# A change to a kernel

A Trainium2 kernel in raw Bass. Each change is traced through the code before it is run; then its result is given, and at the end why.

## The inputs

From the reference program:

~~~python
kernel_name = 'mk_adj_resnorm_d2_adj_r2_3a7ebd'
_drawn_inputs = setup_inputs
def setup_inputs(seed: int=0):
    np.random.seed(seed)
    _w = jnp.asarray
    def _rec_inputs():
        import jax
        import jax.numpy as jnp
        _gk = jax.random.key(seed)
        x = 7.22e-05 + 1 * jax.random.normal(jax.random.fold_in(_gk, 1), (16, 512, 128), jnp.float32)
        _a = jax.random.bernoulli(jax.random.fold_in(_gk, 2), 0.03125, (512, 512))
        _a = jnp.logical_or(_a, jnp.swapaxes(_a, -1, -2))
        _a = jnp.logical_or(_a, jnp.eye(512, dtype=bool))
        _af = _a.astype(jnp.float32)
        _af = _af * jax.random.uniform(jax.random.fold_in(_gk, 3), (512, 512), jnp.float32, 0.05, 0.000976562)
        adj = _af
        return (x, adj)
    x, adj = _rec_inputs()
    def _L0_gnn_setup():
        import jax, jax.numpy as jnp
        import numpy as np
        N_STEPS = 8
        SPATIAL_SCALE = 1.0
        key = jax.random.key(seed)
        ks = jax.random.split(key, 6)
        B, N, D = (32, 512, 128)
        x = jax.random.normal(ks[0], (B, N, D), dtype=jnp.float32)
        adj_mx = jax.random.uniform(ks[1], (N, N), dtype=jnp.float32) / N
        alpha_train = jnp.ones((N,), dtype=jnp.float32)
        w = jnp.eye(D, dtype=jnp.float32) + 0.01 * jax.random.normal(ks[2], (D, D), dtype=jnp.float32)
        d = jax.random.uniform(ks[3], (D,), dtype=jnp.float32)
        fc_in_w = jax.random.normal(ks[4], (D, D), dtype=jnp.float32) * (1.0 / np.sqrt(D))
        fc_in_b = jnp.zeros((D,), dtype=jnp.float32)
        return {'x': x, 'adj_mx': adj_mx, 'alpha_train': alpha_train, 'w': w, 'd': d, 'fc_in_w': fc_in_w, 'fc_in_b': fc_in_b, 'vt': 0}
    _L0_gnn_all = _L0_gnn_setup()
    _L0_gnn_in = {k: v for k, v in _L0_gnn_all.items() if k in ('alpha_train', 'w', 'd', 'fc_in_w', 'fc_in_b')}
    del _L0_gnn_all
    def _L1_gnn_setup():
        import jax, jax.numpy as jnp
        import numpy as np
        B, N, IN_DIM, OUT_DIM, H = (2, 2048, 128, 128, 4)
        HEAD_DIM = OUT_DIM // H
        EDGE_P = 0.01
        key = jax.random.key(seed)
        k1, k2, k3 = jax.random.split(key, 3)
        h = jax.random.normal(k1, (B, N, IN_DIM), dtype=jnp.float32)
        W = jax.random.normal(k2, (IN_DIM, 3 * OUT_DIM), dtype=jnp.float32) / np.sqrt(IN_DIM)
        adj = (jax.random.uniform(k3, (N, N)) < EDGE_P).astype(jnp.float32)
        adj = jnp.maximum(adj, jnp.eye(N, dtype=jnp.float32))
        return {'h': h, 'W': W, 'adj': adj}
    _L1_gnn_all = _L1_gnn_setup()
    _L1_gnn_in = {k: v for k, v in _L1_gnn_all.items() if k in ('W',)}
    del _L1_gnn_all
    return {'x': x, 'adj': adj, 'L0_gnn_alpha_train': _L0_gnn_in['alpha_train'], 'L0_gnn_w': _L0_gnn_in['w'], 'L0_gnn_d': _L0_gnn_in['d'], 'L0_gnn_fc_in_w': _L0_gnn_in['fc_in_w'], 'L0_gnn_fc_in_b': _L0_gnn_in['fc_in_b'], 'L1_gnn_W': _L1_gnn_in['W']}
def setup_inputs(seed=0):
    import zlib
    import numpy as np
    out = dict(_drawn_inputs(seed))
    spreads = {'L0_gnn_alpha_train': (1.0, 0.2), 'L0_gnn_fc_in_b': (0.0, 0.1)}
    factors = {}
    for name, (base, spread) in spreads.items():
        noise = np.random.default_rng([zlib.crc32(name.encode()), seed]).standard_normal(out[name].shape)
        drawn = base * np.exp(spread * noise) if base else spread * noise
        out[name] = jnp.asarray(drawn.astype(out[name].dtype))
    for name, factor in factors.items():
        out[name] = (out[name] * factor).astype(out[name].dtype)
    return out
~~~

## The kernel

This version passes the check below. Parts that the changes do not touch are left out, as marked.

~~~python
from contextlib import ExitStack
import concourse.bass as bass
from concourse import mybir
F32 = mybir.dt.float32
F32R = mybir.dt.float32r
ALU = mybir.AluOpType
ACT = mybir.ActivationFunctionType
B, N, D = 16, 512, 128
P = 128
NT = N // P
GB = 2
GD = GB * D
TU = N // GD
UPS = NT // TU
NG = B // GB
STEPS = 8
DT = 1.0 / STEPS
H = 4
HD = D // H
SCALE = HD ** -0.5
EPS = 1e-5
NEG = -1e30
SLOT = D + 2
RS = STEPS + 1
PW = 3
BLK = RS // PW
QUAD = 32
VW = 4 * HD
KS = 3 * HD
IPG = GB
PREP = IPG
ATT = IPG + 1
U_X, U_Z, U_C = 0, GB, PW * GB
U_B = U_C + UPS
UPG = U_B + (BLK - 1) * UPS
EPB = UPG // 2
EVENTS = [
    ("HORNER", 0, 0), ("TR", 0, 0), ("TR", 0, 1), ("S", 1, 0), ("S", 1, 1),
    ("HORNER", 1, 0),
    ("TR", 0, 2), ("TR", 0, 3), ("S", 1, 2), ("S", 1, 3), ("LN1", 0, 0), ("HORNER", 2, 0),
    ("PV", 0, 0), ("TR", 1, 0), ("TR", 1, 1), ("S", 2, 0), ("S", 2, 1), ("X1T", 0, 0), ("HORNER", 3, 0),
    ("Q", 1, 0), ("TR", 1, 2), ("TR", 1, 3), ("S", 2, 2), ("S", 2, 3), ("K", 2, 0), ("HORNER", 4, 0),
    ("PV", 1, 0), ("TR", 2, 0), ("TR", 2, 1), ("S", 3, 0), ("S", 3, 1), ("HORNER", 5, 0),
    ("TR", 2, 2), ("TR", 2, 3), ("S", 3, 2), ("S", 3, 3), ("CB", 0, 0), ("HORNER", 6, 0),
    ("PV", 2, 0), ("TR", 3, 0), ("TR", 3, 1), ("S0", 0, 0), ("S0", 0, 1), ("HORNER", 7, 0),
    ("TR", 3, 2), ("TR", 3, 3), ("S0", 0, 2), ("S0", 0, 3), ("HORNER", 8, 0),
    ("PV", 3, 0), ("V", 3, 0), ("CB", 1, 0), ("LN2", 0, 0),
]
HORNER = [
    [[("XS", 0), ("XS", 1), ("XT", 0), ("XT", 1)], [("Z", 0)], [("Z", 1)], [("Z", 2)], [("Z", 3)],
     [("C", 0)], [("C", 1)], [], [("BC", 0)]],
    [[("BM", 0)], [("BC", 1)], [("BM", 1)], [("BC", 2)], [("BM", 2)], [("BC", 3)], [("BM", 3)], [], []],
]
PREP_KINDS = ("LN1", "X1T", "Q", "K", "V", "S0")
ATT_KINDS = ("TR", "S", "PV", "CB", "LN2")
MPB = 4
def events(j, horner, prep, att):
    for kind, n, i in EVENTS:
        if kind == "HORNER":
            for piece, m in HORNER[j][n] if horner else ():
                yield piece, m, 0
        elif not (kind in PREP_KINDS and not prep or kind in ATT_KINDS and not att):
            yield kind, n, i
def run_iterations(eng, iteration, last_apart=False):
    for j in range(IPG):
        iteration(0, j, True, False, False)
    for j in range(IPG):
        iteration(1, j, True, True, j > 0)
    with eng.Fori(2, NG - last_apart) as g:
        for j in range(IPG):
            iteration(g, j, True, True, True)
    if last_apart:
        for j in range(IPG):
            iteration(NG - 1, j, True, True, True)
    for j in range(IPG):
        iteration(NG, j, False, True, True)
    iteration(NG + 1, 0, False, False, True)
def carry_waits(eng, passed):
    eng.sem_inc(passed, 1)
def gnn_kernel(nc, x, adj, alpha, w, d, fc_w, fc_b, w_qkv, out):
    with ExitStack() as ctx:
        def sb(name, shape, dt=F32):
            return ctx.enter_context(nc.sbuf_tensor(name, shape, dt))
        def sem(name):
            return ctx.enter_context(nc.semaphore(name))
        ident = sb("ident", [P, P])
        decay_ident = sb("decay_ident", [P, P])
        fold = sb("fold", [P, 2 * HD])
        mask = sb("mask", [P, NT, N])
        PTh = sb("PTh", [P, PW, NT, N], F32R)
        PTl = sb("PTl", [P, PW, NT, N], F32R)
        R = sb("R", [P, RS, D])
# ... lines 93 to 95 left out
        spread = sb("spread", [P, D], F32R)
        Wh = sb("Wh", [P, 3 * D], F32R)
        Wl = sb("Wl", [P, 3 * D], F32R)
        w_sb = sb("w_sb", [P, D])
        wT = sb("wT", [P, D])
        wdT = sb("wdT", [P, D])
        Qm = sb("Qm", [P, D])
        W_sb = sb("W_sb", [P, 3 * D])
        dcol = sb("dcol", [P, 1])
        dclip = sb("dclip", [P, 1])
        alph = sb("alph", [P, NT])
        rate = sb("rate", [P, NT])
        nrate = sb("nrate", [P, NT])
        bcols = sb("bcols", [P, BLK, 3 * QUAD])
        xin = sb("xin", [P, GB, NT, D])
        Xh = sb("Xh", [P, GB, NT, D], F32R)
        Xl = sb("Xl", [P, GB, NT, D], F32R)
        zT = sb("zT", [P, PW, GB, N])
        Yh = sb("Yh", [P, 2, NT, GD], F32R)
        Yl = sb("Yl", [P, 2, NT, GD], F32R)
        u = sb("u", [P, NT, GD])
        x1 = sb("x1", [P, NT, D])
        x1res = sb("x1res", [P, NT, D])
        x1Th = sb("x1Th", [P, N], F32R)
        x1Tl = sb("x1Tl", [P, N], F32R)
        qh = sb("qh", [P, N], F32R)
        ql = sb("ql", [P, N], F32R)
        kh = sb("kh", [P, N], F32R)
        kl = sb("kl", [P, N], F32R)
        Qs = sb("Qs", [P, H, N], F32R)
        Ks = sb("Ks", [P, H, N], F32R)
        V = sb("V", [P, NT, H // 2, 2, VW], F32R)
        Sm = sb("Sm", [P, 2, N])
        negmax = sb("negmax", [P, H * NT])
        E = sb("E", [P, 2, NT, N])
        ETh = sb("ETh", [P, NT, N], F32R)
        ETl = sb("ETl", [P, NT, N], F32R)
# ... lines 133 to 135 left out
        att = sb("att", [P, NT, D])
        y = sb("y", [P, NT, D])
        stats = sb("stats", [P, 2, NT, 6])
        mv = sb("mv", [P, 2, NT, 2])
# ... lines 140 to 146 left out
        def bank(name):
            return ctx.enter_context(nc.psum_tensor(name, [P, N], F32))
# ... lines 149 to 151 left out
        psO = bank("psO")
        psM = bank("psM")
        R_BANKS = [psL[0], psL[1], psO]
        P_BANKS = psS + psE
# ... lines 156 to 161 left out
        c_pool = sem("c_pool")
        dve_passed = sem("dve_passed")
        pool_passed = sem("pool_passed")
# ... lines 165 to 186 left out
        x_high = sem("x_high")
        x_split = sem("x_split")
        x1_done = sem("x1_done")
        x1_kept = sem("x1_kept")
        m_mm = sem("m_mm")
        m_hi = sem("m_hi")
        m_ev = sem("m_ev")
# ... lines 194 to 201 left out
        o_ev = sem("o_ev")
        c_mm = sem("c_mm")
        c_ev = sem("c_ev")
        r_done = sem("r_done")
        z_done = sem("z_done")
        y_done = sem("y_done")
        y_out = sem("y_out")
        ln = [sem("ln1"), sem("ln2")]
        root = [sem("root1"), sem("root2")]
        T_FREE = 2
        C_FREE = 1
        Y_FREE = 16
        def f(ap):
            return ap.bitcast(F32)
        def units(n):
            return slice(n * TU, (n + 1) * TU)
        def v_part(bank_ap, e):
            return bank_ap[:, :].rearrange("p (t b e d) -> p t b e d", b=H // 2, e=2, d=HD)[:, :, :, e, :]
        def s_unit(a, h, i):
            return (a * H + h) * NT + i
        x_v = x.rearrange("b (t p) d -> p b t d", p=P)
        out_v = out.rearrange("b (t p) d -> p b t d", p=P)
        block = ctx.enter_context(nc.Block())
        @block.sync
        def _(sp):
            sp.dma_start(w_sb[:, :], w).then_inc(in_w, 16)
            sp.dma_start(dcol[:, :], d.rearrange("(p a) -> p a", a=1)).then_inc(in_w, 16)
            sp.dma_start(alph[:, :], alpha.rearrange("(t p) -> p t", p=P),
                         allow_slow_non_contiguous=True).then_inc(in_alpha, 16)
            sp.dma_start(adj_sb, adj.rearrange("(t p) m -> p t m", p=P)).then_inc(in_adj, 16)
            sp.dma_start(Rst[:, 0, 1, 0:D], fc_w).then_inc(in_fc, 16)
            sp.dma_start(Rst[:, 0, 1, D:D + 1], fc_b.rearrange("(p a) -> p a", a=1)).then_inc(in_fc, 16)
            sp.dma_start(W_sb[:, :], w_qkv).then_inc(in_qkv, 16)
            sp.dma_start(xin[:, :, :, :], x_v[:, 0:GB]).then_inc(xin_in, 16)
            def iteration(g, j, horner, prep, attend):
                it = g * IPG + j
                if horner and j == 0 and not (isinstance(g, int) and g == NG - 1):
                    sp.wait_ge(l0_mm, UPG * g + GB)
                    sp.wait_ge(x_split, (g + 1) * GB)
                    sp.dma_start(xin[:, :, :, :], x_v[:, bass.ds((g + 1) * GB, GB)]).then_inc(xin_in, 16)
                if prep:
                    sp.wait_ge(m_ev, MPB * (it - PREP) + 3)
                    for h in range(H):
                        if attend:
                            sp.wait_ge(s_mm, s_unit(it - ATT, h, NT))
                        rows = slice(h * HD, (h + 1) * HD)
                        for r, (q, k) in enumerate(((qh, kh), (ql, kh), (qh, kl))):
                            at = slice(r * HD, (r + 1) * HD)
                            sp.dma_start(f(Qs[at, h, :]), f(q[rows, :])).then_inc(stacked[h], 16)
                            sp.dma_start(f(Ks[at, h, :]), f(k[rows, :])).then_inc(stacked[h], 16)
                if attend:
                    sp.wait_ge(y_done, it - ATT + 1)
                    sp.dma_start(out_v[:, bass.ds(it - ATT, 1)],
                                 y[:, :, :].rearrange("p (o t) d -> p o t d", o=1)).then_inc(y_out, 16)
            run_iterations(sp, iteration, last_apart=True)
            sp.wait_ge(y_out, 16 * B + Y_FREE)
        @block.gpsimd
        def _(pool):
            nc.gpsimd.memset(ident[:, :], 0.0).then_inc(c_ident, 1)
            pool.wait_ge(c_ident, 1)
            nc.gpsimd.affine_select(out=ident[:, :], in_=ident[:, :], compare_op=ALU.not_equal, fill=1.0,
                                    base=0, pattern=[[-1, P]], channel_multiplier=1).then_inc(c_ident, 1)
            nc.gpsimd.memset(Rst[:, 1, 1:RS + 1, :], 0.0).then_inc(c_pool, 1)
            nc.gpsimd.memset(Rst[:, 0, 2:RS + 1, :], 0.0)
            nc.gpsimd.memset(Rst[:, 0, 1, D + 1:SLOT], 0.0).then_inc(c_pool, 1)
            nc.gpsimd.memset(Rst[:, :, 0, :], 0.0).then_inc(c_pool, 1)
            nc.gpsimd.memset(bcols[:, :, :], 0.0).then_inc(c_pool, 1)
            nc.gpsimd.memset(f(sel[:, :, :]), 0.0).then_inc(c_pool, 1)
            nc.gpsimd.memset(fold[:, :], 0.0).then_inc(c_pool, 1)
            nc.gpsimd.memset(f(spread[:, :]), 1.0 / P).then_inc(c_pool, 1)
            nc.gpsimd.memset(minus_half[:, :], -0.5).then_inc(c_pow, 1)
            pool.wait_ge(c_pow, 1)
            pool.wait_ge(c_pool, 7)
            for i in range(PW):
                nc.gpsimd.memset(f(sel[:, i, :]).rearrange("p (h r) -> p h r", r=QUAD)[:, 0:3, i:RS:PW],
                                 1.0).then_inc(c_pool, 1)
            for t in range(NT):
                pool.wait_ge(p_hi, t + 1)
                nc.gpsimd.tensor_tensor(Pl[:, t, :], P_sb[:, t, :], f(Ph[:, t, :]),
                                        ALU.subtract).then_inc(p_lo, 1)
            for half in range(4):
                cols = slice(half // 2 * HD, (half // 2 + 1) * HD)
                nc.gpsimd.affine_select(out=fold[:, cols], in_=fold[:, cols], compare_op=ALU.not_equal,
                                        fill=1.0, base=-HD * half, pattern=[[-1, HD]],
                                        channel_multiplier=1).then_inc(c_pool, 1)
                pool.wait_ge(c_pool, 11 + half)
            nc.gpsimd.memset(f(V[:, :, :, :, :]), 0.0).then_inc(c_pool, 1)
            def inverse_root(which, count):
                pool.wait_ge(ln[which], 3 * count + 3)
                nc.gpsimd.tensor_tensor(rstd[:, which, :], var[:, which, :], minus_half[:, :],
                                        ALU.pow).then_inc(root[which], 1)
            def iteration(g, j, horner, prep, attend):
                it = g * IPG + j
                if horner and j == 0:
                    for b in range(GB):
                        pool.wait_ge(x_high, g * GB + b + 1)
                        nc.gpsimd.tensor_tensor(Xl[:, b], xin[:, b], f(Xh[:, b]),
                                                ALU.subtract).then_inc(x_split, 1)
                if prep:
                    batch = it - PREP
                    inverse_root(0, batch)
                    pool.wait_ge(x1_done, batch + 1)
                    pool.wait_ge(z_done, batch)
                    carry_waits(pool, pool_passed)
                    nc.gpsimd.tensor_copy(x1res[:, :, :], x1[:, :, :]).then_inc(x1_kept, 1)
                if attend:
                    inverse_root(1, it - ATT)
            run_iterations(pool, iteration)
        @block.scalar
        def _(act):
# ... lines 312 to 316 left out
            def power_high(i, m):
                act.wait_ge(pt_mm, i * NT + m + 1)
                nc.scalar.activation(PTh[:, i, m, :], P_BANKS[m][:, :], ACT.Copy).then_inc(pt_hi, 1)
# ... lines 320 to 338 left out
            def high(bank_ap, dst):
                return nc.scalar.activation(dst, bank_ap, ACT.Copy)
            def exponential(a, h, i, fresh):
                s = s_unit(a, h, i)
                act.wait_ge(s_max, s + 1)
                if not fresh:
                    act.wait_ge(t_lo, s_unit(a, h - 1, 0) + T_FREE)
                nc.scalar.activation(E[:, h % 2, i, :], Sm[:, i % 2, :], ACT.Exp, scale=-1.0,
                                     bias=negmax[:, h * NT + i:h * NT + i + 1],
                                     accum_out=sums[:, h * NT + i:h * NT + i + 1]).then_inc(s_exp, 1)
            def iteration(g, j, horner, prep, attend):
                it = g * IPG + j
                a, p = it - ATT, it - PREP
                for kind, n, i in events(j, horner, prep, attend):
                    if kind == "XS":
                        if n == 0:
                            act.wait_ge(xin_in, 16 * (g + 1))
                        nc.scalar.activation(Xh[:, n], xin[:, n], ACT.Copy).then_inc(x_high, 1)
                    elif kind in ("XT", "Z"):
                        act.wait_ge(l0_mm, UPG * g + (U_Z if kind == "Z" else U_X) + n + 1)
                        power = 0 if kind == "XT" else n // GB + 1
                        nc.scalar.activation(zT[:, power, n % GB, :], psL[n % 2][:, :],
                                             ACT.Copy).then_inc(l0_ev[n % 2], 1)
                    elif kind == "C":
                        act.wait_ge(l0_mm, UPG * g + U_C + n + 1)
                        high(psL[n % 2][:, :], Yh[:, 0, units(n), :]).then_inc(l0_hi, 1)
                    elif kind == "BM":
                        act.wait_ge(l0_mm, UPG * g + U_B + n + 1)
                        if n < (BLK - 2) * UPS:
                            high(psL[n % 2][:, :], Yh[:, 1, units(n), :]).then_inc(l0_hi, 1)
                        else:
                            if not isinstance(g, int) or g > 0:
                                act.wait_ge(x1_done, g * GB)
                            nc.scalar.activation(u[:, units(n % UPS), :], psL[n % 2][:, :],
                                                 ACT.Copy).then_inc(l0_ev[n % 2], 1)
                    elif kind in ("X1T", "Q", "K", "V"):
                        act.wait_ge(m_mm, MPB * p + n + 1)
                        if kind == "V":
                            for e in range(2):
                                ins = high(v_part(psM, e), V[:, :, :, e, 2 * HD * e:2 * HD * e + HD])
                            ins.then_inc(m_hi, 1)
                            continue
                        if kind == "Q":
                            for h in range(H):
                                act.wait_ge(stacked[h], 6 * 16 * p)
                        dst = {"X1T": x1Th, "Q": qh, "K": kh}[kind]
                        high(psM[:, :], dst[:, :]).then_inc(m_hi, 1)
                    elif kind == "S":
                        exponential(a, n, i, False)
                    elif kind == "S0":
                        exponential(p, 0, i, not attend)
                    elif kind == "TR":
                        act.wait_ge(t_mm, s_unit(a, n, i) + 1)
                        high(psE[i % 2][:, :], ETh[:, i, :]).then_inc(t_hi, 1)
                    elif kind == "PV" and n % 2 == 1:
                        act.wait_ge(o_mm, a * 2 + n // 2 + 1)
                        nc.scalar.activation(oT[:, n // 2, :], psO[:, :], ACT.Copy).then_inc(o_ev, 1)
            run_iterations(act, iteration)
        @block.tensor
        def _(pe):
            mm = nc.tensor.matmul
            def repeated(ap, times):
                return bass.AP(ap.tensor, ap.offset, [list(ap.ap[0]), [0, times], list(ap.ap[-1])])
# ... lines 402 to 406 left out
            def recurrence(t):
                pe.wait_ge(rec_ev, t + 1)
                for c in range(t // 3 + 1):
                    k0, k1 = 3 * c, min(3 * c + 3, t + 1)
                    last = mm(R_BANKS[c][:, 0:(k1 - k0) * SLOT], Qm[:, :],
                              Rst[:, t % 2, 1 + k0:1 + k1, :], start=True, stop=True)
                last.then_inc(rec_mm, 1)
# ... lines 414 to 464 left out
            def next_unit(g, index):
                if not isinstance(g, int) or g > 0 or index >= 2:
                    pe.wait_ge(l0_ev[index % 2], EPB * g + index // 2)
# ... lines 468 to 502 left out
            def scores(a, h, i, fresh):
                s = s_unit(a, h, i)
                if i == 0:
                    pe.wait_ge(stacked[h], 6 * 16 * (a + 1))
                if not fresh or i >= 2:
                    pe.wait_ge(s_max, s - 1)
                mm(psS[i % 2][:, :], Qs[0:KS, h, i * P:(i + 1) * P], Ks[0:KS, h, :],
                   start=True, stop=True).then_inc(s_mm, 1)
            def iteration(g, j, horner, prep, attend):
                it = g * IPG + j
                a, p = it - ATT, it - PREP
                for kind, n, i in events(j, horner, prep, attend):
                    if kind in ("X1T", "Q", "K", "V"):
                        pe.wait_ge(m_ev, MPB * p + n)
                    if kind == "XT":
# ... lines 518 to 535 left out
                    elif kind == "X1T":
                        pe.wait_ge(x1_done, p + 1)
                        for t in range(NT):
                            last = nc.tensor.transpose(psM[:, t * P:(t + 1) * P], x1[:, t, :], ident[:, :])
                        last.then_inc(m_mm, 1)
                    elif kind in ("Q", "K"):
                        cols = slice(0, D) if kind == "Q" else slice(D, 2 * D)
                        mm(psM[:, :], Wh[:, cols], x1Th[:, :], start=True, stop=False)
                        mm(psM[:, :], Wh[:, cols], x1Tl[:, :], start=False, stop=False)
                        mm(psM[:, :], Wl[:, cols], x1Th[:, :], start=False, stop=True).then_inc(m_mm, 1)
                    elif kind == "V":
                        cols = slice(2 * D, 3 * D)
# ... lines 548 to 566 left out
                    elif kind == "PV":
                        pe.wait_ge(t_lo, s_unit(a, n, NT) + T_FREE)
                        if n % 2 == 0:
                            pe.wait_ge(c_ev, a * 2 + n // 2 + C_FREE)
                        if n == 0:
                            pe.wait_ge(m_ev, MPB * (a + 1))
                        for t in range(NT):
                            for part in (ETh, ETl):
                                last = mm(psO[:, :], V[:, t, n // 2, n % 2, :], part[:, t, :],
                                          start=(n % 2 == 0 and t == 0 and part is ETh),
                                          stop=(n % 2 == 1 and t == NT - 1 and part is ETl))
                        if n % 2 == 1:
                            last.then_inc(o_mm, 1)
                    elif kind == "CB":
                        pe.wait_ge(o_ev, a * 2 + n + 1)
                        for t in range(NT):
                            last = mm(psO[:, t * 2 * HD:(t + 1) * 2 * HD], oT[:, n, t * P:(t + 1) * P],
                                      fold[:, :], start=True, stop=True)
                        last.then_inc(c_mm, 1)
            run_iterations(pe, iteration)
        @block.vector
        def _(dve):
            V_ = nc.vector
# ... lines 590 to 609 left out
            def recurrence(t):
                old, new = t % 2, (t + 1) % 2
                dve.wait_ge(rec_mm, t + 1)
                dve.wait_ge(rec_ev, t + 1)
                for c in range(t // 3 + 1):
                    k0, k1 = 3 * c, min(3 * c + 3, t + 1)
                    V_.tensor_tensor(Rst[:, new, 1 + k0:1 + k1, :],
                                     R_BANKS[c][:, 0:(k1 - k0) * SLOT].rearrange("p (k s) -> p k s", s=SLOT),
                                     Rst[:, old, k0:k1, :], ALU.add)
                V_.tensor_copy(Rst[:, new, 2 + t, :], Rst[:, old, 1 + t, :]).then_inc(rec_ev, 1)
            def power_low(i, m):
                dve.wait_ge(pt_hi, i * NT + m + 1)
                V_.tensor_tensor(PTl[:, i, m, :], P_BANKS[m][:, :], f(PTh[:, i, m, :]),
                                 ALU.subtract).then_inc(pt_lo, 1)
# ... lines 624 to 637 left out
            for m in range(NT):
                power_low(1, m)
                recurrence(4 + m)
            dve.wait_ge(c_pool, 4)
            dve.wait_ge(rec_ev, STEPS + 1)
            last_r = Rst[:, STEPS % 2]
            for h in range(3):
                k_cols = bass.AP(bcols, h * QUAD, [list(bcols[:, 0, 0:1].ap[0]), [3 * QUAD + PW, BLK], [1, PW]])
                ins = V_.tensor_copy(k_cols, last_r[:, 1:1 + RS, D].rearrange("p (q i) -> p q i", i=PW))
            ins.then_inc(bias_in, 1)
            V_.tensor_tensor(last_r[:, 1, 0:D], last_r[:, 1, 0:D], ident[:, :], ALU.add).then_inc(bias_in, 1)
            power_low(2, 0)
            dve.wait_ge(bias_hi, 1)
            V_.tensor_tensor(rb[2 * QUAD:3 * QUAD, :, :], psM[2 * QUAD:3 * QUAD, 0:BLK * D].rearrange(
                "p (q d) -> p q d", d=D), f(rb[2 * QUAD:3 * QUAD, :, :]), ALU.subtract).then_inc(bias_lo, 1)
            power_low(2, 1)
            dve.wait_ge(bias_hi, 2)
# ... lines 655 to 664 left out
            V_.memset(rec[:, :], 0.0).then_inc(t_lo, T_FREE)
            V_.memset(y[:, :, :], 0.0).then_inc(y_out, Y_FREE)
            V_.memset(negmax[:, :], 0.0).then_inc(c_ev, C_FREE)
            def low(bank_ap, hi, dst):
                return V_.tensor_tensor(dst, bank_ap, f(hi), ALU.subtract)
            def layernorm(which, count, src, dst, before_write):
                s = ln[which]
                for t in range(NT):
                    ins = V_.bn_stats(stats[:, which, t, :], src(t))
                ins.then_inc(s, 1)
                dve.wait_ge(s, 3 * count + 1)
                carry_waits(dve, dve_passed)
                for t in range(NT):
                    ins = V_.bn_aggr(mv[:, which, t, :], stats[:, which, t, :])
                ins.then_inc(s, 1)
                dve.wait_ge(s, 3 * count + 2)
                V_.tensor_scalar(var[:, which, :], mv[:, which, :, 1], EPS, None, ALU.add).then_inc(s, 1)
                dve.wait_ge(root[which], count + 1)
                before_write()
                for t in range(NT):
                    ins = V_.tensor_scalar(dst[:, t, :], src(t), mv[:, which, t, 0:1],
                                           rstd[:, which, t:t + 1], ALU.subtract, ALU.mult)
                return ins
            def maximum(a, h, i, fresh):
                s = s_unit(a, h, i)
                at = h * NT + i
                dve.wait_ge(s_mm, s + 1)
                if not fresh or i >= 2:
                    dve.wait_ge(s_exp, s - 1)
                carry_waits(dve, dve_passed)
                V_.tensor_tensor_reduce(out=Sm[:, i % 2, :], in0=psS[i % 2][:, :], in1=mask[:, i, :],
                                        scale=-SCALE, scalar=3e38, op0=ALU.add, op1=ALU.min,
                                        accum_out=negmax[:, at:at + 1]).then_inc(s_max, 1)
            def iteration(g, j, horner, prep, attend):
                it = g * IPG + j
                a, p = it - ATT, it - PREP
                for kind, n, i in events(j, horner, prep, attend):
                    if kind == "C" or kind == "BM" and n < (BLK - 2) * UPS:
                        number = n if kind == "C" else UPS + n
                        dve.wait_ge(l0_hi, (BLK - 1) * UPS * g + number + 1)
                        low(psL[n % 2][:, :], Yh[:, number // UPS, units(n), :],
                            Yl[:, number // UPS, units(n), :]).then_inc(l0_ev[n % 2], 1)
                    elif kind == "LN1":
                        for bank_ev in l0_ev:
                            dve.wait_ge(bank_ev, EPB * g)
                        def x1_free():
                            dve.wait_ge(x1_kept, p)
                        layernorm(0, p, lambda t: u[:, t, j * D:(j + 1) * D], x1, x1_free).then_inc(x1_done, 1)
                    elif kind in ("X1T", "Q", "K", "V"):
                        dve.wait_ge(m_hi, MPB * p + n + 1)
                        if kind == "V":
                            for e in range(2):
                                ins = low(v_part(psM, e), V[:, :, :, e, 2 * HD * e:2 * HD * e + HD],
                                          V[:, :, :, e, 2 * HD * e + HD:2 * HD * (e + 1)])
                            ins.then_inc(m_ev, 1)
                        else:
                            h_, l_ = {"X1T": (x1Th, x1Tl), "Q": (qh, ql), "K": (kh, kl)}[kind]
                            low(psM[:, :], h_[:, :], l_[:, :]).then_inc(m_ev, 1)
                    elif kind == "S":
                        maximum(a, n, i, False)
                    elif kind == "S0":
                        maximum(p, 0, i, not attend)
                    elif kind == "TR":
                        dve.wait_ge(t_hi, s_unit(a, n, i) + 1)
                        low(psE[i % 2][:, :], ETh[:, i, :], ETl[:, i, :]).then_inc(t_lo, 1)
                    elif kind == "CB":
                        dve.wait_ge(c_mm, a * 2 + n + 1)
                        V_.reciprocal(rec[:, :], sums[:, n * 2 * NT:(n + 1) * 2 * NT]).then_inc(r_done, 1)
                        dve.wait_ge(r_done, 6 + a * 2 + n + 1)
                        r_b = bass.AP(rec, 0, [list(rec[:, :].ap[0]), [1, NT], [NT, 2], [0, HD]])
                        V_.tensor_tensor(
                            att[:, :, n * 2 * HD:(n + 1) * 2 * HD].rearrange("p t (e d) -> p t e d", e=2),
                            psO[:, 0:NT * 2 * HD].rearrange("p (t e d) -> p t e d", e=2, d=HD), r_b,
                            ALU.mult).then_inc(c_ev, 1)
                    elif kind == "LN2":
                        dve.wait_ge(c_ev, a * 2 + 2 + C_FREE)
                        dve.wait_ge(x1_kept, a + 1)
                        V_.tensor_tensor(att[:, :, :], att[:, :, :], x1res[:, :, :], ALU.add).then_inc(z_done, 1)
                        dve.wait_ge(z_done, a + 1)
                        def y_free():
                            dve.wait_ge(y_out, 16 * a + Y_FREE)
                        layernorm(1, a, lambda t: att[:, t, :], y, y_free).then_inc(y_done, 1)
            run_iterations(dve, iteration)
_INS = ["x", "adj", "L0_gnn_alpha_train", "L0_gnn_w", "L0_gnn_d", "L0_gnn_fc_in_w", "L0_gnn_fc_in_b", "L1_gnn_W"]
def kernel(**inputs):
    import numpy as _np
    import concourse.bacc as _bacc
    from concourse import mybir as _mybir
    from concourse.bass_utils import run_bass_kernel_spmd as _run
    nc = _bacc.Bacc("TRN2", target_bir_lowering=False, num_devices=1)
    arrays, args = {}, []
    for name in _INS:
        a = _np.ascontiguousarray(inputs[name])
        arrays[f"in_{name}_dram"] = a
        args.append(nc.dram_tensor(f"in_{name}_dram", a.shape, _mybir.dt.from_np(a.dtype), kind="ExternalInput").ap())
    args.append(nc.dram_tensor("out_0_dram", (B, N, D), _mybir.dt.float32, kind="ExternalOutput").ap())
    gnn_kernel(nc, *args)
    r = _run(nc, [arrays], core_ids=[0])
    return r.results[0]["out_0_dram"]
~~~

## The check

Each version is built for the chip and then run in the instruction-level simulator with its race detector on. The run must end, and the outputs must be finite and agree with the reference within bounds. A version can fail by a data race, a semaphore race, a deadlock, NaN or inf, wrong values, a read of memory that it has not written, or a refusal by the build. The simulator fills memory that was never written with NaN and refuses most reads of bytes that still belong to an earlier tile.

## Change 1, to the kernel above

~~~diff
--- before.py
+++ after.py
@@ -30,51 +30,60 @@
 IPG = GB
 PREP = IPG
 ATT = IPG + 1
+END = IPG + 2
 U_X, U_Z, U_C = 0, GB, PW * GB
 U_B = U_C + UPS
 UPG = U_B + (BLK - 1) * UPS
 EPB = UPG // 2
 EVENTS = [
-    ("HORNER", 0, 0), ("TR", 0, 0), ("TR", 0, 1), ("S", 1, 0), ("S", 1, 1),
+    ("HORNER", 0, 0), ("TR", 0, 0), ("TR", 0, 1), ("S", 1, 0), ("S", 1, 1), ("LN1A", 0, 0),
     ("HORNER", 1, 0),
-    ("TR", 0, 2), ("TR", 0, 3), ("S", 1, 2), ("S", 1, 3), ("LN1", 0, 0), ("HORNER", 2, 0),
-    ("PV", 0, 0), ("TR", 1, 0), ("TR", 1, 1), ("S", 2, 0), ("S", 2, 1), ("X1T", 0, 0), ("HORNER", 3, 0),
-    ("Q", 1, 0), ("TR", 1, 2), ("TR", 1, 3), ("S", 2, 2), ("S", 2, 3), ("K", 2, 0), ("HORNER", 4, 0),
-    ("PV", 1, 0), ("TR", 2, 0), ("TR", 2, 1), ("S", 3, 0), ("S", 3, 1), ("HORNER", 5, 0),
-    ("TR", 2, 2), ("TR", 2, 3), ("S", 3, 2), ("S", 3, 3), ("CB", 0, 0), ("HORNER", 6, 0),
-    ("PV", 2, 0), ("TR", 3, 0), ("TR", 3, 1), ("S0", 0, 0), ("S0", 0, 1), ("HORNER", 7, 0),
-    ("TR", 3, 2), ("TR", 3, 3), ("S0", 0, 2), ("S0", 0, 3), ("HORNER", 8, 0),
-    ("PV", 3, 0), ("V", 3, 0), ("CB", 1, 0), ("LN2", 0, 0),
+    ("TR", 0, 2), ("TR", 0, 3), ("S", 1, 2), ("S", 1, 3), ("CBF", 1, 0), ("LN2A", 0, 0), ("LN1B", 0, 0),
+    ("HORNER", 2, 0), ("PV", 0, 0),
+    ("TR", 1, 0), ("TR", 1, 1), ("S", 2, 0), ("S", 2, 1), ("LN2B", 0, 0),
+    ("HORNER", 3, 0), ("X1T", 0, 0),
+    ("TR", 1, 2), ("TR", 1, 3), ("S", 2, 2), ("S", 2, 3),
+    ("HORNER", 4, 0), ("Q", 1, 0), ("PV", 1, 0),
+    ("TR", 2, 0), ("TR", 2, 1), ("S", 3, 0), ("S", 3, 1), ("K", 2, 0),
+    ("HORNER", 5, 0), ("CB", 0, 0),
+    ("TR", 2, 2), ("TR", 2, 3), ("S", 3, 2), ("S", 3, 3),
+    ("HORNER", 6, 0), ("PV", 2, 0),
+    ("TR", 3, 0), ("TR", 3, 1), ("S0", 0, 0), ("S0", 0, 1),
+    ("HORNER", 7, 0),
+    ("TR", 3, 2), ("TR", 3, 3), ("S0", 0, 2), ("S0", 0, 3),
+    ("HORNER", 8, 0), ("V", 3, 0), ("PV", 3, 0),
 ]
 HORNER = [
-    [[("XS", 0), ("XS", 1), ("XT", 0), ("XT", 1)], [("Z", 0)], [("Z", 1)], [("Z", 2)], [("Z", 3)],
-     [("C", 0)], [("C", 1)], [], [("BC", 0)]],
-    [[("BM", 0)], [("BC", 1)], [("BM", 1)], [("BC", 2)], [("BM", 2)], [("BC", 3)], [("BM", 3)], [], []],
+    [[("XS", 0), ("XS", 1)], [("XT", 0), ("XT", 1)], [("Z", 0)], [("Z", 1)], [("Z", 2)], [("Z", 3)],
+     [("C", 0)], [("C", 1)], [("BC", 0)]],
+    [[], [("BM", 0)], [("BC", 1)], [("BM", 1)], [("BC", 2)], [("BM", 2)], [("BC", 3)], [("BM", 3)], []],
 ]
-PREP_KINDS = ("LN1", "X1T", "Q", "K", "V", "S0")
-ATT_KINDS = ("TR", "S", "PV", "CB", "LN2")
+PREP_KINDS = ("LN1A", "LN1B", "X1T", "Q", "K", "V", "S0")
+ATT_KINDS = ("TR", "S", "PV", "CB")
+END_KINDS = ("CBF", "LN2A", "LN2B")
 MPB = 4
-def events(j, horner, prep, att):
+def events(j, horner, prep, att, end):
     for kind, n, i in EVENTS:
         if kind == "HORNER":
             for piece, m in HORNER[j][n] if horner else ():
                 yield piece, m, 0
-        elif not (kind in PREP_KINDS and not prep or kind in ATT_KINDS and not att):
+        elif prep and kind in PREP_KINDS or att and kind in ATT_KINDS or end and kind in END_KINDS:
             yield kind, n, i
 def run_iterations(eng, iteration, last_apart=False):
     for j in range(IPG):
-        iteration(0, j, True, False, False)
+        iteration(0, j, True, False, False, False)
     for j in range(IPG):
-        iteration(1, j, True, True, j > 0)
+        iteration(1, j, True, True, j > 0, False)
     with eng.Fori(2, NG - last_apart) as g:
         for j in range(IPG):
-            iteration(g, j, True, True, True)
+            iteration(g, j, True, True, True, True)
     if last_apart:
         for j in range(IPG):
-            iteration(NG - 1, j, True, True, True)
+            iteration(NG - 1, j, True, True, True, True)
     for j in range(IPG):
-        iteration(NG, j, False, True, True)
-    iteration(NG + 1, 0, False, False, True)
+        iteration(NG, j, False, True, True, True)
+    iteration(NG + 1, 0, False, False, True, True)
+    iteration(NG + 1, 1, False, False, False, True)
 def carry_waits(eng, passed):
     eng.sem_inc(passed, 1)
 def gnn_kernel(nc, x, adj, alpha, w, d, fc_w, fc_b, w_qkv, out):
@@ -84,7 +93,6 @@
         def sem(name):
             return ctx.enter_context(nc.semaphore(name))
         ident = sb("ident", [P, P])
-        decay_ident = sb("decay_ident", [P, P])
         fold = sb("fold", [P, 2 * HD])
         mask = sb("mask", [P, NT, N])
         PTh = sb("PTh", [P, PW, NT, N], F32R)
@@ -96,17 +104,11 @@
         spread = sb("spread", [P, D], F32R)
         Wh = sb("Wh", [P, 3 * D], F32R)
         Wl = sb("Wl", [P, 3 * D], F32R)
-        w_sb = sb("w_sb", [P, D])
-        wT = sb("wT", [P, D])
-        wdT = sb("wdT", [P, D])
-        Qm = sb("Qm", [P, D])
-        W_sb = sb("W_sb", [P, 3 * D])
         dcol = sb("dcol", [P, 1])
         dclip = sb("dclip", [P, 1])
         alph = sb("alph", [P, NT])
         rate = sb("rate", [P, NT])
         nrate = sb("nrate", [P, NT])
-        bcols = sb("bcols", [P, BLK, 3 * QUAD])
         xin = sb("xin", [P, GB, NT, D])
         Xh = sb("Xh", [P, GB, NT, D], F32R)
         Xl = sb("Xl", [P, GB, NT, D], F32R)
@@ -114,8 +116,7 @@
         Yh = sb("Yh", [P, 2, NT, GD], F32R)
         Yl = sb("Yl", [P, 2, NT, GD], F32R)
         u = sb("u", [P, NT, GD])
-        x1 = sb("x1", [P, NT, D])
-        x1res = sb("x1res", [P, NT, D])
+        x1 = sb("x1", [P, 2, NT, D])
         x1Th = sb("x1Th", [P, N], F32R)
         x1Tl = sb("x1Tl", [P, N], F32R)
         qh = sb("qh", [P, N], F32R)
@@ -124,8 +125,12 @@
         kl = sb("kl", [P, N], F32R)
         Qs = sb("Qs", [P, H, N], F32R)
         Ks = sb("Ks", [P, H, N], F32R)
-        V = sb("V", [P, NT, H // 2, 2, VW], F32R)
+        V = sb("V", [P, 2, NT, H // 2, 2, VW], F32R)
+        w_sb, wT, wdT, Qm = (x1[:, 0, t, :] for t in range(4))
+        decay_ident = x1[:, 1, 3, :]
+        bcols = bass.AP(x1, NT * D, [list(x1[:, 0, 0, :].ap[0]), [3 * QUAD, BLK], [1, 3 * QUAD]])
         Sm = sb("Sm", [P, 2, N])
+        W_sb = Sm[:, 0, 0:3 * D]
         negmax = sb("negmax", [P, H * NT])
         E = sb("E", [P, 2, NT, N])
         ETh = sb("ETh", [P, NT, N], F32R)
@@ -187,7 +192,6 @@
         x_high = sem("x_high")
         x_split = sem("x_split")
         x1_done = sem("x1_done")
-        x1_kept = sem("x1_kept")
         m_mm = sem("m_mm")
         m_hi = sem("m_hi")
         m_ev = sem("m_ev")
@@ -233,12 +237,16 @@
             sp.dma_start(Rst[:, 0, 1, D:D + 1], fc_b.rearrange("(p a) -> p a", a=1)).then_inc(in_fc, 16)
             sp.dma_start(W_sb[:, :], w_qkv).then_inc(in_qkv, 16)
             sp.dma_start(xin[:, :, :, :], x_v[:, 0:GB]).then_inc(xin_in, 16)
-            def iteration(g, j, horner, prep, attend):
+            def iteration(g, j, horner, prep, attend, end):
                 it = g * IPG + j
                 if horner and j == 0 and not (isinstance(g, int) and g == NG - 1):
                     sp.wait_ge(l0_mm, UPG * g + GB)
                     sp.wait_ge(x_split, (g + 1) * GB)
                     sp.dma_start(xin[:, :, :, :], x_v[:, bass.ds((g + 1) * GB, GB)]).then_inc(xin_in, 16)
+                if end:
+                    sp.wait_ge(y_done, it - END + 1)
+                    sp.dma_start(out_v[:, bass.ds(it - END, 1)],
+                                 y[:, :, :].rearrange("p (o t) d -> p o t d", o=1)).then_inc(y_out, 16)
                 if prep:
                     sp.wait_ge(m_ev, MPB * (it - PREP) + 3)
                     for h in range(H):
@@ -249,10 +257,6 @@
                             at = slice(r * HD, (r + 1) * HD)
                             sp.dma_start(f(Qs[at, h, :]), f(q[rows, :])).then_inc(stacked[h], 16)
                             sp.dma_start(f(Ks[at, h, :]), f(k[rows, :])).then_inc(stacked[h], 16)
-                if attend:
-                    sp.wait_ge(y_done, it - ATT + 1)
-                    sp.dma_start(out_v[:, bass.ds(it - ATT, 1)],
-                                 y[:, :, :].rearrange("p (o t) d -> p o t d", o=1)).then_inc(y_out, 16)
             run_iterations(sp, iteration, last_apart=True)
             sp.wait_ge(y_out, 16 * B + Y_FREE)
         @block.gpsimd
@@ -285,27 +289,25 @@
                                         fill=1.0, base=-HD * half, pattern=[[-1, HD]],
                                         channel_multiplier=1).then_inc(c_pool, 1)
                 pool.wait_ge(c_pool, 11 + half)
-            nc.gpsimd.memset(f(V[:, :, :, :, :]), 0.0).then_inc(c_pool, 1)
+            nc.gpsimd.memset(f(V[:, :, :, :, :, :]), 0.0).then_inc(c_pool, 1)
             def inverse_root(which, count):
                 pool.wait_ge(ln[which], 3 * count + 3)
                 nc.gpsimd.tensor_tensor(rstd[:, which, :], var[:, which, :], minus_half[:, :],
                                         ALU.pow).then_inc(root[which], 1)
-            def iteration(g, j, horner, prep, attend):
+            def iteration(g, j, horner, prep, attend, end):
                 it = g * IPG + j
                 if horner and j == 0:
                     for b in range(GB):
                         pool.wait_ge(x_high, g * GB + b + 1)
                         nc.gpsimd.tensor_tensor(Xl[:, b], xin[:, b], f(Xh[:, b]),
                                                 ALU.subtract).then_inc(x_split, 1)
-                if prep:
-                    batch = it - PREP
-                    inverse_root(0, batch)
-                    pool.wait_ge(x1_done, batch + 1)
-                    pool.wait_ge(z_done, batch)
-                    carry_waits(pool, pool_passed)
-                    nc.gpsimd.tensor_copy(x1res[:, :, :], x1[:, :, :]).then_inc(x1_kept, 1)
-                if attend:
-                    inverse_root(1, it - ATT)
+                if not prep and end:
+                    inverse_root(1, it - END)
+                elif prep and end:
+                    inverse_root(0, it - PREP)
+                    inverse_root(1, it - END)
+                elif prep:
+                    inverse_root(0, it - PREP)
             run_iterations(pool, iteration)
         @block.scalar
         def _(act):
@@ -346,10 +348,10 @@
                 nc.scalar.activation(E[:, h % 2, i, :], Sm[:, i % 2, :], ACT.Exp, scale=-1.0,
                                      bias=negmax[:, h * NT + i:h * NT + i + 1],
                                      accum_out=sums[:, h * NT + i:h * NT + i + 1]).then_inc(s_exp, 1)
-            def iteration(g, j, horner, prep, attend):
+            def iteration(g, j, horner, prep, attend, end):
                 it = g * IPG + j
-                a, p = it - ATT, it - PREP
-                for kind, n, i in events(j, horner, prep, attend):
+                a, p, e = it - ATT, it - PREP, it - END
+                for kind, n, i in events(j, horner, prep, attend, end):
                     if kind == "XS":
                         if n == 0:
                             act.wait_ge(xin_in, 16 * (g + 1))
@@ -374,8 +376,8 @@
                     elif kind in ("X1T", "Q", "K", "V"):
                         act.wait_ge(m_mm, MPB * p + n + 1)
                         if kind == "V":
-                            for e in range(2):
-                                ins = high(v_part(psM, e), V[:, :, :, e, 2 * HD * e:2 * HD * e + HD])
+                            for e_ in range(2):
+                                ins = high(v_part(psM, e_), V[:, j, :, :, e_, 2 * HD * e_:2 * HD * e_ + HD])
                             ins.then_inc(m_hi, 1)
                             continue
                         if kind == "Q":
@@ -508,10 +510,10 @@
                     pe.wait_ge(s_max, s - 1)
                 mm(psS[i % 2][:, :], Qs[0:KS, h, i * P:(i + 1) * P], Ks[0:KS, h, :],
                    start=True, stop=True).then_inc(s_mm, 1)
-            def iteration(g, j, horner, prep, attend):
+            def iteration(g, j, horner, prep, attend, end):
                 it = g * IPG + j
-                a, p = it - ATT, it - PREP
-                for kind, n, i in events(j, horner, prep, attend):
+                a, p, e = it - ATT, it - PREP, it - END
+                for kind, n, i in events(j, horner, prep, attend, end):
                     if kind in ("X1T", "Q", "K", "V"):
                         pe.wait_ge(m_ev, MPB * p + n)
                     if kind == "XT":
@@ -536,7 +538,7 @@
                     elif kind == "X1T":
                         pe.wait_ge(x1_done, p + 1)
                         for t in range(NT):
-                            last = nc.tensor.transpose(psM[:, t * P:(t + 1) * P], x1[:, t, :], ident[:, :])
+                            last = nc.tensor.transpose(psM[:, t * P:(t + 1) * P], x1[:, j, t, :], ident[:, :])
                         last.then_inc(m_mm, 1)
                     elif kind in ("Q", "K"):
                         cols = slice(0, D) if kind == "Q" else slice(D, 2 * D)
@@ -572,13 +574,13 @@
                             pe.wait_ge(m_ev, MPB * (a + 1))
                         for t in range(NT):
                             for part in (ETh, ETl):
-                                last = mm(psO[:, :], V[:, t, n // 2, n % 2, :], part[:, t, :],
+                                last = mm(psO[:, :], V[:, 1 - j, t, n // 2, n % 2, :], part[:, t, :],
                                           start=(n % 2 == 0 and t == 0 and part is ETh),
                                           stop=(n % 2 == 1 and t == NT - 1 and part is ETl))
                         if n % 2 == 1:
                             last.then_inc(o_mm, 1)
-                    elif kind == "CB":
-                        pe.wait_ge(o_ev, a * 2 + n + 1)
+                    elif kind in ("CB", "CBF"):
+                        pe.wait_ge(o_ev, (a if kind == "CB" else e) * 2 + n + 1)
                         for t in range(NT):
                             last = mm(psO[:, t * 2 * HD:(t + 1) * 2 * HD], oT[:, n, t * P:(t + 1) * P],
                                       fold[:, :], start=True, stop=True)
@@ -642,7 +644,8 @@
             dve.wait_ge(rec_ev, STEPS + 1)
             last_r = Rst[:, STEPS % 2]
             for h in range(3):
-                k_cols = bass.AP(bcols, h * QUAD, [list(bcols[:, 0, 0:1].ap[0]), [3 * QUAD + PW, BLK], [1, PW]])
+                k_cols = bass.AP(x1, bcols.offset + h * QUAD,
+                                 [list(bcols.ap[0]), [3 * QUAD + PW, BLK], [1, PW]])
                 ins = V_.tensor_copy(k_cols, last_r[:, 1:1 + RS, D].rearrange("p (q i) -> p q i", i=PW))
             ins.then_inc(bias_in, 1)
             V_.tensor_tensor(last_r[:, 1, 0:D], last_r[:, 1, 0:D], ident[:, :], ALU.add).then_inc(bias_in, 1)
@@ -667,7 +670,7 @@
             V_.memset(negmax[:, :], 0.0).then_inc(c_ev, C_FREE)
             def low(bank_ap, hi, dst):
                 return V_.tensor_tensor(dst, bank_ap, f(hi), ALU.subtract)
-            def layernorm(which, count, src, dst, before_write):
+            def moments(which, count, src):
                 s = ln[which]
                 for t in range(NT):
                     ins = V_.bn_stats(stats[:, which, t, :], src(t))
@@ -679,10 +682,10 @@
                 ins.then_inc(s, 1)
                 dve.wait_ge(s, 3 * count + 2)
                 V_.tensor_scalar(var[:, which, :], mv[:, which, :, 1], EPS, None, ALU.add).then_inc(s, 1)
+            def normalise(which, count, src, dst):
                 dve.wait_ge(root[which], count + 1)
-                before_write()
                 for t in range(NT):
-                    ins = V_.tensor_scalar(dst[:, t, :], src(t), mv[:, which, t, 0:1],
+                    ins = V_.tensor_scalar(dst(t), src(t), mv[:, which, t, 0:1],
                                            rstd[:, which, t:t + 1], ALU.subtract, ALU.mult)
                 return ins
             def maximum(a, h, i, fresh):
@@ -695,27 +698,28 @@
                 V_.tensor_tensor_reduce(out=Sm[:, i % 2, :], in0=psS[i % 2][:, :], in1=mask[:, i, :],
                                         scale=-SCALE, scalar=3e38, op0=ALU.add, op1=ALU.min,
                                         accum_out=negmax[:, at:at + 1]).then_inc(s_max, 1)
-            def iteration(g, j, horner, prep, attend):
+            def iteration(g, j, horner, prep, attend, end):
                 it = g * IPG + j
-                a, p = it - ATT, it - PREP
-                for kind, n, i in events(j, horner, prep, attend):
+                a, p, e = it - ATT, it - PREP, it - END
+                for kind, n, i in events(j, horner, prep, attend, end):
                     if kind == "C" or kind == "BM" and n < (BLK - 2) * UPS:
                         number = n if kind == "C" else UPS + n
                         dve.wait_ge(l0_hi, (BLK - 1) * UPS * g + number + 1)
                         low(psL[n % 2][:, :], Yh[:, number // UPS, units(n), :],
                             Yl[:, number // UPS, units(n), :]).then_inc(l0_ev[n % 2], 1)
-                    elif kind == "LN1":
+                    elif kind == "LN1A":
                         for bank_ev in l0_ev:
                             dve.wait_ge(bank_ev, EPB * g)
-                        def x1_free():
-                            dve.wait_ge(x1_kept, p)
-                        layernorm(0, p, lambda t: u[:, t, j * D:(j + 1) * D], x1, x1_free).then_inc(x1_done, 1)
+                        moments(0, p, lambda t: u[:, t, j * D:(j + 1) * D])
+                    elif kind == "LN1B":
+                        normalise(0, p, lambda t: u[:, t, j * D:(j + 1) * D],
+                                  lambda t: x1[:, j, t, :]).then_inc(x1_done, 1)
                     elif kind in ("X1T", "Q", "K", "V"):
                         dve.wait_ge(m_hi, MPB * p + n + 1)
                         if kind == "V":
-                            for e in range(2):
-                                ins = low(v_part(psM, e), V[:, :, :, e, 2 * HD * e:2 * HD * e + HD],
-                                          V[:, :, :, e, 2 * HD * e + HD:2 * HD * (e + 1)])
+                            for e_ in range(2):
+                                ins = low(v_part(psM, e_), V[:, j, :, :, e_, 2 * HD * e_:2 * HD * e_ + HD],
+                                          V[:, j, :, :, e_, 2 * HD * e_ + HD:2 * HD * (e_ + 1)])
                             ins.then_inc(m_ev, 1)
                         else:
                             h_, l_ = {"X1T": (x1Th, x1Tl), "Q": (qh, ql), "K": (kh, kl)}[kind]
@@ -727,23 +731,24 @@
                     elif kind == "TR":
                         dve.wait_ge(t_hi, s_unit(a, n, i) + 1)
                         low(psE[i % 2][:, :], ETh[:, i, :], ETl[:, i, :]).then_inc(t_lo, 1)
-                    elif kind == "CB":
-                        dve.wait_ge(c_mm, a * 2 + n + 1)
+                    elif kind in ("CB", "CBF"):
+                        done = (a if kind == "CB" else e) * 2 + n + 1
+                        dve.wait_ge(c_mm, done)
                         V_.reciprocal(rec[:, :], sums[:, n * 2 * NT:(n + 1) * 2 * NT]).then_inc(r_done, 1)
-                        dve.wait_ge(r_done, 6 + a * 2 + n + 1)
+                        dve.wait_ge(r_done, 6 + done)
                         r_b = bass.AP(rec, 0, [list(rec[:, :].ap[0]), [1, NT], [NT, 2], [0, HD]])
                         V_.tensor_tensor(
                             att[:, :, n * 2 * HD:(n + 1) * 2 * HD].rearrange("p t (e d) -> p t e d", e=2),
                             psO[:, 0:NT * 2 * HD].rearrange("p (t e d) -> p t e d", e=2, d=HD), r_b,
                             ALU.mult).then_inc(c_ev, 1)
-                    elif kind == "LN2":
-                        dve.wait_ge(c_ev, a * 2 + 2 + C_FREE)
-                        dve.wait_ge(x1_kept, a + 1)
-                        V_.tensor_tensor(att[:, :, :], att[:, :, :], x1res[:, :, :], ALU.add).then_inc(z_done, 1)
-                        dve.wait_ge(z_done, a + 1)
-                        def y_free():
-                            dve.wait_ge(y_out, 16 * a + Y_FREE)
-                        layernorm(1, a, lambda t: att[:, t, :], y, y_free).then_inc(y_done, 1)
+                    elif kind == "LN2A":
+                        dve.wait_ge(c_ev, e * 2 + 2 + C_FREE)
+                        V_.tensor_tensor(att[:, :, :], att[:, :, :], x1[:, j, :, :], ALU.add).then_inc(z_done, 1)
+                        dve.wait_ge(z_done, e + 1)
+                        moments(1, e, lambda t: att[:, t, :])
+                    elif kind == "LN2B":
+                        dve.wait_ge(y_out, 16 * e + Y_FREE)
+                        normalise(1, e, lambda t: att[:, t, :], lambda t: y[:, t, :]).then_inc(y_done, 1)
             run_iterations(dve, iteration)
 _INS = ["x", "adj", "L0_gnn_alpha_train", "L0_gnn_w", "L0_gnn_d", "L0_gnn_fc_in_w", "L0_gnn_fc_in_b", "L1_gnn_W"]
 def kernel(**inputs):
~~~

### Trace

1. The hunks in order.
 - EVENTS/HORNER: LN1 and LN2 are split into A and B parts. CB 1 becomes CBF, one iteration later. XT and the later pieces move one HORNER slot. `V` now precedes PV 3.
 - `events`/`run_iterations`: a flag `end` is added, with END = 4 and one more tail iteration.
 - Buffers: x1 and V become double, and x1res goes. w_sb, wT, wdT, Qm, decay_ident and bcols become views of x1, and W_sb becomes a view of Sm.
 - Semaphores: x1_kept goes.
 - SP: the output DMA moves ahead of the stacking DMAs and uses `it - END`.
 - Pool: the copy is removed, and there are two roots per iteration.
 - ACT: V is indexed by j.
 - PE: x1 by j, V by 1 - j, CBF.
 - DVE: k_cols, `moments`/`normalise`, V by j, CBF, LN2A/LN2B.

2. Constants and trips. TU = 2, UPS = 2, U_C = 6, U_B = 8, UPG = 12, EPB = 6, NG = 8.
 - it=2 has p=0. it=3 has p=1, a=0. it=4 has p=2, a=1, e=0.
 - it=17 has p=15, a=14, e=13. it=18 has a=15, e=14. it=19 (9,1) has e=15.
 - Every batch meets each stage once. Since it = 2g+j, p and e have parity j and a has parity 1-j, so x1[:, j], V[:, j] and V[:, 1-j] pick the right halves, the tail included.

3. Do the aliased views overlap? x1 has 1024 elements per partition. w_sb to Qm take 0..511, bcols takes 512..799 (3·96 from NT·D), and decay_ident takes 896..1023. The largest k_cols element is 64 + 2·99 + 2 = 264, below 288, based on `bcols.offset`. W_sb takes 384 of the 512 in Sm[:, 0]. They are disjoint. Slicing an AP again is already done with `last_r = Rst[:, STEPS % 2]`.

4. Can the first x1 write strike a setup reader? The first is LN1B at it=2. Before it, LN1A waits `dve.wait_ge(bank_ev, EPB * g)`, with value 6 on both banks. Those counts include ACT's BM copies, which waited for PE's l0_mm. PE matmuls complete in program order and the ACT queue is FIFO, so the setup reads of both engines lie earlier; Pool's bcols memset is covered by `dve.wait_ge(c_pool, 4)`. Sm is first rewritten at S0 of it=2, later still on DVE. The setup readers themselves are partly left out, but this gate orders any that PE or ACT issue. Their DMA arrivals precede their use through in_w and in_qkv, in left-out lines.

5. What did x1_kept guard, and what takes its place? LN2A for e reads x1[:, j], and LN1B for p = e+2 overwrites it. EVENTS puts LN2A before LN1B on DVE, and `dve.wait_ge(z_done, e + 1)` waits for that read. PE's X1T of the old batch was closed two iterations earlier, when DVE waited m_hi after m_mm. The new X1T waits x1_done p+1. The order holds without the copy.

6. u: may ACT overwrite it too soon now that normalise is separate? BM 2 at (g,1) waits `x1_done` ≥ 2g, and that iteration's LN1B is batch 2g-1, bringing x1_done to exactly 2g. It stands before HORNER 2, while BM 2 is in HORNER 5. For g=1: batches 0 and 1 are done, value 2. No cycle: LN1B needs root 0, which Pool computes after ln1 reaches 3p+3.

7. Is a wait on l0_ev open to mixed increments? Per bank: one XT, two Z, one C, two BM, which is 6. At j=0, XT of the new group comes after the old BM copies on ACT, and DVE's own increments are earlier in its program, so 6g means the old group. At j=1 the value is already passed.

8. Pool order against DVE. Pool runs Xl (j=0), root 0 of p, root 1 of e. DVE does LN1A, CBF, LN2A, LN1B, LN2B. ln1 is signalled before ln2, and LN1B and LN2B need the roots in that order. XS precedes LN1A, so Xl blocks nothing. At it=2,3 only root 0 runs; at it=18,19 only root 1. The counts match.

9. psO and oT. PE order per trip: CBF e, PV 0, PV 1, CB 0, PV 2, PV 3.
 - At it=4: CBF waits o_ev ≥ 2, which was met by PV 3 at it=3. DVE brings c_ev to 3 (including C_FREE).
 - PV 0 of a=1 waits c_ev ≥ 2·1+0+1 = 3. CB 0 brings 4, and PV 2 waits 2+1+1 = 4.
 - oT[:, 1] is rewritten only after PV 3, which lies behind CBF on PE.
 - At it=3, PV 0 waits 1, the memset's. PV 3 leaves psO untouched until ACT's o_ev, which CBF needs.

10. sums and att with the delayed half. CBF reads columns 8..15 of e. S 2 of a, which refills 8..11, comes later in EVENTS, and its exponential waits s_max from DVE after the reciprocal (closed by r_done ≥ 6+done; for e=0, 8). CB 0 reads 0..7 before S0 refills 0..3. CB 0 writes half of att after LN2B has read all of it: between them on DVE the maximum of S 3 0 waits `s_exp` for S 2 2, whose own maximum follows LN2B. LN2A's wait 2e+3 covers both halves.

11. V. ACT writes V[:, j] after m_mm for V of p. Its previous readers are PV of p-2, at it-1, before that matmul on PE. PV 3 of the current trip reads the other half. The memset covers both halves and still gives one c_pool increment. PV 0 waits m_ev 4(a+1), so all of its V is split.

12. Does SP deadlock? In (g,0) it waits l0_mm 12g+2 (HORNER 1), then y_done (before HORNER 3), then m_ev for K, then s_mm through S 3. This follows EVENTS. S 1..3 of a use stacks issued a trip earlier; S0 needs only stacked[0]. LN2B waits y_out 16e+16, and the DMA of e-1 was issued the trip before, with one in flight. The final wait is 16·16+16.

13. Operands and space. V's slices keep four dimensions and no new engine touches PSUM. Per partition: V +8192, x1/x1res net 0, aliases -5248, so +2944 bytes. Buffer declarations are left out, so the total cannot be formed; a refusal for space cannot be excluded.

14. rstd and var reuse: Pool's next write waits ln of the next batch, which DVE signals after normalise. `e_` avoids shadowing the batch index e on ACT and DVE; on PE, CBF comes before any left-out V code.

15. Weighing: no printed line leads to a failure. The riskiest new access is LN1B's first write over Qm, bcols and decay_ident, closed by `dve.wait_ge(bank_ev, EPB * g)`. What remains is left-out setup code and the SBUF total. The forecast is a pass.

Verdict before the run: it passes the check (chance of passing: 86 in 100).

### Result

The version passed the check.

## Why change 1 passed

A near version failed with a data race:

~~~text
RaceCondition: Single-core race (core 0)
WRITE(V) without proper synchronization with prior op READ(V) which is PE instruction #788, but this WRITE is only synchronized with PE instructions through #786.
Prior Instruction I-2341 :  PE Matmult out=[dt.float32@psO_set:[[512, 128], [1, 512]]] in=[dt.float32r@ETl_set:[[2048, 128], [1, 512]], dt.float32r@V_set+384:[[2048, 128], [1, 128]]] start_tensor_calc=False stop_tensor_calc=False tile_size=(128, 128) tile_position=(0, 0) 
Current Instruction I-741 : ACT Activation out=[dt.float32r@V_set+192:[[2048, 128], [256, 8], [1, 32]]] in=[dt.float32@psM_set+32:[[512, 128], [64, 8], [1, 32]], 0, 1, 0] func=ActivationFunctionType.Copy  update:S[m_hi]++1
~~~

From that version to this one (the hunks that bear on the fault; 5 others are left out):

~~~diff
--- before.py
+++ after.py
@@ -133,6 +126,10 @@
         Qs = sb("Qs", [P, H, N], F32R)
         Ks = sb("Ks", [P, H, N], F32R)
-        V = sb("V", [P, NT, H // 2, 2, VW], F32R)
+        V = sb("V", [P, 2, NT, H // 2, 2, VW], F32R)
+        w_sb, wT, wdT, Qm = (x1[:, 0, t, :] for t in range(4))
+        decay_ident = x1[:, 1, 3, :]
+        bcols = bass.AP(x1, NT * D, [list(x1[:, 0, 0, :].ap[0]), [3 * QUAD, BLK], [1, 3 * QUAD]])
         Sm = sb("Sm", [P, 2, N])
+        W_sb = Sm[:, 0, 0:3 * D]
         negmax = sb("negmax", [P, H * NT])
         E = sb("E", [P, 2, NT, N])
@@ -380,6 +377,6 @@
                         act.wait_ge(m_mm, MPB * p + n + 1)
                         if kind == "V":
-                            for e in range(2):
-                                ins = high(v_part(psM, e), V[:, :, :, e, 2 * HD * e:2 * HD * e + HD])
+                            for e_ in range(2):
+                                ins = high(v_part(psM, e_), V[:, j, :, :, e_, 2 * HD * e_:2 * HD * e_ + HD])
                             ins.then_inc(m_hi, 1)
                             continue
@@ -578,5 +575,5 @@
                         for t in range(NT):
                             for part in (ETh, ETl):
-                                last = mm(psO[:, :], V[:, t, n // 2, n % 2, :], part[:, t, :],
+                                last = mm(psO[:, :], V[:, 1 - j, t, n // 2, n % 2, :], part[:, t, :],
                                           start=(n % 2 == 0 and t == 0 and part is ETh),
                                           stop=(n % 2 == 1 and t == NT - 1 and part is ETl))
@@ -720,7 +718,7 @@
                         dve.wait_ge(m_hi, MPB * p + n + 1)
                         if kind == "V":
-                            for e in range(2):
-                                ins = low(v_part(psM, e), V[:, :, :, e, 2 * HD * e:2 * HD * e + HD],
-                                          V[:, :, :, e, 2 * HD * e + HD:2 * HD * (e + 1)])
+                            for e_ in range(2):
+                                ins = low(v_part(psM, e_), V[:, j, :, :, e_, 2 * HD * e_:2 * HD * e_ + HD],
+                                          V[:, j, :, :, e_, 2 * HD * e_ + HD:2 * HD * (e_ + 1)])
                             ins.then_inc(m_ev, 1)
                         else:
~~~

The riskiest place is the new order `("V", 3, 0), ("PV", 3, 0)`. ACT splits V of batch p while PE may still run PV 3 of batch a. ACT's only PE gate there is `act.wait_ge(m_mm, MPB * p + n + 1)`, met by the V projection, which now lies before PV 3 in PE's program. The old kernel issued PV 3 first. The Trainium skill's TensorE page says matmuls complete in program order, so the same wait then covered that read.

The near version keeps one V. The read at `V_set+384` is head 3, t = 0, through `ETl`. ACT's write starts at +192 with step 256, so its second run, 448 to 479, lies inside 384 to 511. PE is ordered only through #786, likely the V projection's last matmul, while the read is #788.

The passing version writes `V[:, j, ...]` and reads `V[:, 1 - j, ...]`. The half being written was last read by PV of batch p-2, one iteration earlier and before this projection on PE, so `m_mm` covers it. The deciding rule comes from code and message: a semaphore orders only what precedes its increment, so a reader behind it needs other bytes or a later increment that the writer waits for.

The trace in hindsight. The forecast was right. Step 11 decided it: the half written was last read by PV of p-2, and PV 3 of the current trip reads the other half. Step 15 named the x1 overlay as riskiest; the near run shows V was the tight place. Its single "first write over Qm, bcols and decay_ident" is really two writes: LN1B at it=2 writes `x1[:, 0]`, which holds w_sb to Qm, and LN1B at it=3 writes `x1[:, 1]`, which holds bcols and decay_ident. Both stand behind the same gate value, 6.

Step 1 has one false statement, "XT and the later pieces move one HORNER slot": `("BC", 0)` stays in slot 8. The numbers in the other steps recount correctly.

Step 4 rested partly on left-out setup readers, and step 13 could not form the SBUF total. The pass settles both for the build and the simulator. Nothing was run on a chip.

To carry over. When a reorder puts a buffer's refill ahead of its last read, check whether the refill's wait still covers that read on the reading engine; if not, follow both indices through the parity to see that they name different halves.
